# A change to a kernel

A Trainium2 kernel in raw Bass. Each change is traced through the code before it is run; then its result is given, and at the end why.

## The inputs

From the reference program:

~~~python
kernel_name = 'mk_gnn_preln_d1_gnn_r8_646952'
_drawn_inputs = setup_inputs
def setup_inputs(seed: int=0):
    np.random.seed(seed)
    _w = jnp.asarray
    def _rec_inputs():
        import jax
        import jax.numpy as jnp
        _gk = jax.random.key(seed)
        x = -0.000202 + 1 * jax.random.normal(jax.random.fold_in(_gk, 1), (12500, 64), jnp.float32)
        src = jax.random.randint(jax.random.fold_in(_gk, 2), (200000,), 0, 12500, jnp.int32)
        dst = jax.random.randint(jax.random.fold_in(_gk, 3), (200000,), 0, 12500, jnp.int32)
        _o = jnp.argsort(dst, stable=True)
        src = src[_o]
        dst = dst[_o]
        edge_attr_64 = -8.16379e-05 + 0.999858 * jax.random.normal(jax.random.fold_in(_gk, 12), (200000, 64), jnp.float32)
        return (x, src, dst, edge_attr_64)
    x, src, dst, edge_attr_64 = _rec_inputs()
    def _L0_gnn_setup():
        import jax, jax.numpy as jnp
        import numpy as np
        N_NODES = 12500
        N_EDGES = 200000
        IN_SIZE = 64
        OUT_SIZE = 64
        N_HEADS = 2
        NEG_SLOPE = 0.2
        BN_EPS = 1e-05
        key = jax.random.key(seed)
        ks = jax.random.split(key, 8)
        atom = jax.random.normal(ks[0], (N_NODES, IN_SIZE), dtype=jnp.float32)
        bond = jax.random.normal(ks[1], (N_EDGES, IN_SIZE), dtype=jnp.float32)
        W = jax.random.normal(ks[2], (IN_SIZE, OUT_SIZE * N_HEADS), dtype=jnp.float32) * 0.1
        attn_l = jax.random.normal(ks[3], (N_HEADS, OUT_SIZE), dtype=jnp.float32) * 0.1
        attn_r = jax.random.normal(ks[4], (N_HEADS, OUT_SIZE), dtype=jnp.float32) * 0.1
        bn_gamma = jnp.ones((OUT_SIZE,), dtype=jnp.float32)
        bn_beta = jnp.zeros((OUT_SIZE,), dtype=jnp.float32)
        src = jax.random.randint(ks[5], (N_EDGES,), 0, N_NODES, dtype=jnp.int32)
        dst = jax.random.randint(ks[6], (N_EDGES,), 0, N_NODES, dtype=jnp.int32)
        return {'atom': atom, 'bond': bond, 'W': W, 'attn_l': attn_l, 'attn_r': attn_r, 'bn_gamma': bn_gamma, 'bn_beta': bn_beta, 'src': src, 'dst': dst}
    _L0_gnn_all = _L0_gnn_setup()
    _L0_gnn_in = {k: v for k, v in _L0_gnn_all.items() if k in ('W', 'attn_l', 'attn_r', 'bn_gamma', 'bn_beta')}
    del _L0_gnn_all
    return {'x': x, 'src': src, 'dst': dst, 'edge_attr_64': edge_attr_64, 'L0_gnn_W': _L0_gnn_in['W'], 'L0_gnn_attn_l': _L0_gnn_in['attn_l'], 'L0_gnn_attn_r': _L0_gnn_in['attn_r'], 'L0_gnn_bn_gamma': _L0_gnn_in['bn_gamma'], 'L0_gnn_bn_beta': _L0_gnn_in['bn_beta']}
def setup_inputs(seed=0):
    import zlib
    import numpy as np
    out = dict(_drawn_inputs(seed))
    spreads = {'L0_gnn_bn_gamma': (1.0, 0.2), 'L0_gnn_bn_beta': (0.0, 0.1)}
    factors = {}
    for name, (base, spread) in spreads.items():
        noise = np.random.default_rng([zlib.crc32(name.encode()), seed]).standard_normal(out[name].shape)
        drawn = base * np.exp(spread * noise) if base else spread * noise
        out[name] = jnp.asarray(drawn.astype(out[name].dtype))
    for name, factor in factors.items():
        out[name] = (out[name] * factor).astype(out[name].dtype)
    return out
~~~

## The kernel

This version passes the check below. Parts that the changes do not touch are left out, as marked.

~~~python
import concourse.bass as bass
from concourse import mybir
from contextlib import ExitStack
N, E, F, H = 12500, 200000, 64, 2
P = 128
EPP = 2
GROUP = P * EPP
WIN = 32
CG = 16
CT = CG * EPP
NQ = 4
GQ, TQ = CG // NQ, CT // NQ
# ... lines 13 to 30 left out
NACC = N + WIN
# ... lines 32 to 35 left out
F1 = F + 1
# ... lines 37 to 48 left out
PRE = NZ - 6
# ... lines 50 to 55 left out
COL_G = 12
COL_FIRST = NCH
COL_BUFS = 4
COL_BATCH = 32
COL_BATCHES = (6, 1)
COL_ROUND = sum(COL_BATCHES)
def col_tiles(c):
    if c < COL_FIRST:
        return []
    return [(j, COL_G) for j in range(1 if c % 4 == 1 or c == NCH - 1 else EPP)]
def cols_upto(c):
    return sum(len(col_tiles(i)) for i in range(c + 1))
def col_batches_upto(c):
    n = cols_upto(c) * P // COL_BATCH
    return n - n // COL_ROUND, n // COL_ROUND
def row_tiles(c):
    if c < ROW_FIRST:
        return []
    if c == NCH - 1:
        return [(0, NGR - 1 - c * CG)]
    m = c - ROW_FIRST
    return [(EPP - 1, CG - 1)] if (m + 1) * ROW_SHARE // ROW_SPAN > m * ROW_SHARE // ROW_SPAN else []
ROW_CHUNKS = [c for c in range(NCH) if row_tiles(c)]
def rows_of_tile(c, j, g):
    return min(P, E - (c * CG + g) * GROUP - j * P)
def rows_due(n):
    return sum(rows_of_tile(c, *row_tiles(c)[0]) for c in ROW_CHUNKS[n % ROW_BUFS:n + 1:ROW_BUFS])
ZIN = NZ - 1
def z_upto(c):
    return max(0, min(c - LAG + 1 + 2 * (c == NCH - 1), ZIN))
def gnn_kernel(nc, x, src, dst, ea, w_l, gb_l, src_l, src_q, src_c, dst_l, dst_pad, dst_n, dst_r, base_l, base_q, base_o, ea_t, out):
    f32, i32, u8 = mybir.dt.float32, mybir.dt.int32, mybir.dt.uint8
    ALU, ACT, AX = mybir.AluOpType, mybir.ActivationFunctionType, mybir.AxisListType
    def view(ap, dims, off=0):
        return bass.AP(ap.tensor, ap.offset + off, [list(ap.ap[0])] + [list(d) for d in dims])
    with ExitStack() as ctx:
        def sb(name, shape, dt=f32):
            return ctx.enter_context(nc.sbuf_tensor(name, shape, dt))
        def sem(name):
            return ctx.enter_context(nc.semaphore(name))
        h_tab = nc.dram_tensor("h_tab", (N, FH), f32, kind="Internal").ap()
        er_tab = nc.dram_tensor("er_tab", ((EW_ROWS + WIN) * H,), f32, kind="Internal").ap()
        hT_tab = nc.dram_tensor("hT_tab", (F, N), f32, kind="Internal").ap()
        state_tab = nc.dram_tensor("state_tab", (N, SROW), f32, kind="Internal").ap()
        acc = sb("acc", [P, H, NACC])
        accf = acc[:, :, :].rearrange("p h n -> p (h n)")
        GS, ES, BS = CT * FH, CT * F1, CG // 2 * GROUP
        XR = GS + ES + BS
        work = sb("work", [P, XR + NZ * NR * F])
        assert XR <= NZ * NR * F and (NCH - 1) % 2 == 0 and EPP * NH == N
        gat = [view(work[:, :], [[CG * FH, EPP], [FH, CG], [1, FH]], i * XR) for i in range(2)]
        edge = [view(work[:, :], [[CG * F1, EPP], [F1, CG], [1, F1]], i * XR + GS) for i in range(2)]
        bt = [view(work[:, :], [[GROUP, CG // 2], [1, GROUP]], i * XR + GS + ES) for i in range(2)]
        xres = view(work[:, :], [[NR * F, NZ], [1, NR * F]], XR)
        zT = view(accf, [[NP_, NZ], [1, NP_]])
        Z_IN = NZ - 5
        HALF = F // H
        CP = P - HALF
        hT_cols = view(acc[CP:P, 0, :], [[NACC, H], [1, N]])
        onehot = sb("onehot", [P, CT, WIN])
        scaled = sb("scaled", [P, CT, H, WIN])
        ohT_i = sb("ohT_i", [P, NB4, GROUP], i32)
        ohT = ohT_i[:, :, :].bitcast(f32)
        srcI = sb("srcI", [P, NCH, EPP, CG], i32)
        rel_i = sb("rel_i", [P, NCH, EPP, CG], i32)
        rel = rel_i[:, :, :, :].bitcast(f32)
        er_run = sb("er_run", [P, NOG, WIN, H])
        er_idx = sb("er_idx", [P, NOG], i32)
        er_all = sb("er_all", [P, NOG * OWC])
        er_st = sb("er_st", [P, NB4, H, CG])
        own = sb("own", [P, NB4, CG])
        elh = sb("elh", [P, 2, EPP, H, CG])
        offs = sb("offs", [P, P], i32)
        coffs, coffs_t, coffs_u = (sb(n, [P, EPP * P], i32) for n in ("coffs", "coffs_t", "coffs_u"))
        row_tile = sb("row_tile", [P, ROW_BUFS, FH])
        cols = sb("cols", [P, COL_BUFS, H, P])
        col_w = sb("col_w", [P, H, H, CG])
        raw_mv = sb("raw_mv", [P, 2, EPP, CG])
        ident = sb("ident", [P, P])
        ones = sb("ones", [P, P])
        iota_i = sb("iota_i", [P, WIN], i32)
        part_i = sb("part_i", [P, 1], i32)
        part = sb("part", [P, 1])
        zero1 = sb("zero1", [P, 1])
        wlr = sb("wlr", [P, 2 * H])
        wlr2 = sb("wlr2", [P, EPP * 2 * H])
        wpair = sb("wpair", [P, CG // 2, H, CG])
        wb = sb("wb", [P, H, F])
        flag = sb("flag", [P, 1], i32)[BP:BP + 1]
        flag_n = sb("flag_n", [P, 2])[BP:BP + 1]
        wz = sb("wz", [F1, H, F1])
# ... lines 147 to 149 left out
        sdif = sb("sdif", [R2, GROUP])
        pT = sb("pT", [R2, GROUP])
# ... lines 152 to 164 left out
        head_in = sb("head_in", [1, H, CG + 1])
        carry = sb("carry", [R2, 2, R2])
        cin, cout = (carry[0:1, i, :].rearrange("p (h g) -> p h g", h=H) for i in range(2))
        cc = sb("cc", [R2, 2, R2])
        fmax = sb("fmax", [1, H, 1])
        fdif = sb("fdif", [1, H])
        fexp = sb("fexp", [1, H])
# ... lines 172 to 200 left out
        zrow = lend((EW_ROWS + WIN - N) * H)[0:1]
# ... lines 202 to 230 left out
        g_e, g_prod, g_s, g_diag, g_sb = piece(F1), piece(F), piece(H), piece(H, GT), piece(H, GT)
        g_mx, g_dif, g_ex, g_u = piece(H), piece(2 * H), piece(2 * H), piece(H, F1)
# ... lines 233 to 235 left out
        p_m = ctx.enter_context(nc.psum_tensor("p_m", [P, 512], f32))
# ... lines 237 to 241 left out
        fb_ps = p_m[0:F1, 64:64 + H]
        tgt = p_m[:, 128:128 + NCH * NB4]
        iota = p_m[:, 512 - WIN:512]
# ... lines 245 to 310 left out
        v_steps = sem("v_steps")
# ... lines 312 to 320 left out
        open_diff = sem("open_diff")
        open_exp = sem("open_exp")
        open_all = sem("open_all")
        diff_ok = sem("diff_ok")
        p_ok = sem("p_ok")
        p_turned = sem("p_turned")
        scaled_ok = sem("scaled_ok")
        sums_made = sem("sums_made")
        sums_added = sem("sums_added")
# ... lines 330 to 369 left out
        def base_regs(c, g0, g1, which=mybir.EngineType.DVE):
# ... lines 371 to 379 left out
        def sum_home(c, g):
            if c < NCH - 1:
                return po[g // 8], (g % 8) * H * WIN
            return (po[0], po[1], pt[1], p_s)[g // 4], (g % 4) * H * WIN
# ... lines 384 to 398 left out
        h_bytes = h_tab.rearrange("n f -> (n f)").bitcast(u8)
# ... lines 400 to 408 left out
        def z_turned(b):
            return z_bank(b)[:, NR * H * F1:NR * H * F1 + NP_]
# ... lines 411 to 425 left out
        def _(sp):
            sp.dma_start(srcI[:, 0:RAW], src_l[:, 0:RAW]).then_inc(src0_in, 16)
            sp.dma_start(srcI[:, RAW:NCH], src_l[:, RAW:NCH]).then_inc(src_in, 16)
            sp.dma_start(drw_i[0:RP], bass.AP(dst_pad.tensor, 1, [[GROUP, RP], [RP * GROUP, RG], [1, GW]])).then_inc(drw_in, 16)
# ... lines 430 to 443 left out
            sp.dma_start(base_b, bass.AP(base_l.tensor, 0, [[0, P], [1, NGP]])).then_inc(base_in, 16)
            for a in range(CG // NB4):
                sp.dma_start(base_4[a * WIN:(a + 1) * WIN].rearrange("p c b -> p (c b)"),
                             bass.AP(base_q.tensor, a * NCH * NB4, [[0, WIN], [1, NCH * NB4]])).then_inc(base_in, 16)
# ... lines 448 to 462 left out
            sp.dma_start(er_tab[N * H:(EW_ROWS + WIN) * H].rearrange("(p e) -> p e", p=1), zrow[:, :]).then_inc(ertab_in, 16)
# ... lines 464 to 468 left out
            def load_rows(c, part):
                b0 = sum(BATCHES) * (c - ROW_FIRST + 1) + part * BATCHES[0]
                for n, r0 in batches[b0:b0 + BATCHES[part]]:
                    if n >= ROW_BUFS:
                        sp.wait_ge(e_ok, NQ * (ROW_CHUNKS[n - ROW_BUFS] + 1))
                    for p, r in enumerate(far_regs(ROW_CHUNKS[n], r0, r0 + BATCH), r0):
                        sp.dma_start(row_tile[p:p + 1, n % ROW_BUFS, :].bitcast(u8),
                                     h_bytes[bass.ds(r, FH * 4)].rearrange("(o f) -> o f", o=1)
# ... lines 477 to 486 left out
            for c in range(1, NCH):
# ... lines 488 to 493 left out
                if c >= ROW_FIRST - 1:
                    sp.wait_ge(p_turned, c)
                    load_rows(c, 1)
            sp.wait_ge(zT_ok, Z_IN)
            sp.dma_start(zT[F:P, 0:Z_IN, :], view(acc[0:F, 1, :], [[NP_, Z_IN], [1, NP_]])).then_inc(z_packed, 16)
# ... lines 499 to 503 left out
            with if_flag(sp, ENG.SP):
# ... lines 505 to 507 left out
                with sp.Fori(0, E // GT) as i:
                    sp.wait_ge(q_free, i + 1)
                    for t, sm, a in ((g_src, q_src, src), (g_dst, q_dst, dst)):
                        sp.dma_start(t, a[bass.ds(i * GT, GT)].rearrange("(p o) -> p o", o=1)).then_inc(sm, 16)
                    row = dst[bass.ds(i * GT, GT)]
                    sp.dma_start(g_row_i, row.rearrange("(o e) -> o e", o=1).broadcast_to([GT, GT])).then_inc(q_row, 16)
                    sp.dma_start(g_ea, ea[bass.ds(i * GT, GT), :]).then_inc(q_ea, 16)
                sp.wait_ge(q_free, E // GT + 1)
                with sp.Fori(0, N // GT) as b:
                    sp.wait_ge(q_state_turned, b + 1)
                    sp.dma_start(g_old, state_tab[bass.ds(b * GT, GT), :]).then_inc(q_state_in, 16)
# ... lines 519 to 524 left out
        def _(pool):
            nc.gpsimd.iota(part_i[:, :], [[1, 1]], base=0, channel_multiplier=1).then_inc(const_ok, 1)
            nc.gpsimd.memset(ident[:, :], 0.0).then_inc(const_ok, 1)
            nc.gpsimd.iota(iota_i[:, :], [[1, WIN]], base=0, channel_multiplier=0).then_inc(const_ok, 1)
            pool.wait_ge(const_ok, 3)
            nc.gpsimd.affine_select(out=ident[:, :], in_=ident[:, :], compare_op=ALU.not_equal, fill=1.0, base=0,
                                    pattern=[[-1, P]], channel_multiplier=1).then_inc(ident_ok, 1)
            nc.gpsimd.iota(due_all[:, 0:NCH - LAG - 1], [[ZBL, NCH - LAG - 1]], base=ZBL, channel_multiplier=0
                           ).then_inc(const_ok, 1)
            c = NCH - 1
            nc.gpsimd.iota(due_all[:, c - LAG:c - LAG + 1], [[0, 1]], base=ZBL * z_upto(c), channel_multiplier=0
                           ).then_inc(const_ok, 1)
            def keep_step(c, at):
                if c >= LEAD:
                    keep_step_late(c, at)
                elif c == RAW + 2:
                    if at == 7:
                        pool.wait_ge(sums_made, 2 * (c - 2))
                    elif at == 16:
                        pool.wait_ge(p_turned, c - 1)
                    elif at == 27:
                        pool.wait_ge(p_turned, c)
                elif c == RAW + 1:
                    if at == 4:
                        pool.wait_ge(scores_made, c - 2)
                    elif at == 11:
                        pool.wait_ge(p_turned, c - 2)
                    elif at == 19:
                        pool.wait_ge(sums_made, 2 * (c - 2))
                    elif at == 27:
                        pool.wait_ge(p_turned, c - 1)
                elif c == RAW:
                    if at == 15:
                        pool.wait_ge(own_turned, 1)
                    elif at == 22:
                        pool.wait_ge(er_added, 1)
                    elif at == 28:
                        pool.wait_ge(e_ok, NQ * RAW)
                elif c == RAW - 1 and 3 <= at <= 24 and at % 3 == 0:
                    pool.wait_ge(hT_ok, len(HT) - (25 - at) // 2)
            def keep_step_late(c, at):
                last = c == NCH - 1
                if at == 1:
                    pool.wait_ge(sums_made, 2 * (c - 1))
                elif at == (13 if last else 17):
                    pool.wait_ge(p_turned, c - (c == LEAD or last))
                elif last and at == 22:
                    pool.wait_ge(sums_made, 2 * c)
            def gather(c, k):
# ... lines 574 to 576 left out
                for n, (j, g) in enumerate(tiles_of(c, k), EPP * GQ * k):
                    keep_step(c, n)
                    row = gat[q][:, j, g, 0:F] if c < RAW else gat[q][:, j, g, :]
                    pool.indirect_dma_start(out=row, out_offset=None, in_=x if c < RAW else h_tab,
                                            in_offset=bass.IndirectOffsetOnAxis(ap=srcI[:, c, j, g:g + 1], axis=0)
# ... lines 582 to 590 left out
            for q in range(NOG):
                n = min(P, NGP - q * P)
                pool.indirect_dma_start(out=er_run[0:n, q].rearrange("p n h -> p (n h)"), out_offset=None, in_=er_runs,
                                        in_offset=bass.IndirectOffsetOnAxis(ap=er_idx[0:n, q:q + 1], axis=0)
# ... lines 595 to 601 left out
            with if_flag(pool, ENG.Pool):
# ... lines 603 to 605 left out
                at = bass.IndirectOffsetOnAxis
                pool.wait_ge(q_init, 1)
                nc.gpsimd.affine_select(out=g_below, in_=ones[0:GT, 0:GT], compare_op=ALU.is_gt, fill=0.0, base=0,
                                        pattern=[[-1, GT]], channel_multiplier=1).then_inc(q_free, 1)
                pool.wait_ge(q_cleared, 16)
                with pool.Fori(0, E // GT) as i:
                    wait_for(q_src, 16)
                    pool.indirect_dma_start(out=g_h, out_offset=None, in_=h_tab,
                                            in_offset=at(ap=g_src, axis=0)).then_inc(q_h, 16)
                    wait_for(q_dst, 16)
                    pool.indirect_dma_start(out=g_er, out_offset=None, in_=er_tab.rearrange("(n h) -> n h", h=H),
                                            in_offset=at(ap=g_dst, axis=0)).then_inc(q_er, 16)
                    pool.indirect_dma_start(out=g_old, out_offset=None, in_=state_tab,
                                            in_offset=at(ap=g_dst, axis=0)).then_inc(q_old, 16)
                    wait_for(q_new, 1)
                    pool.indirect_dma_start(out=state_tab, out_offset=at(ap=g_to, axis=0), in_=g_new, in_offset=None,
# ... lines 622 to 625 left out
        def _(act):
# ... lines 627 to 665 left out
            root(2)
            keep_h(0)
            root(3)
            for i in range(1, len(QS)):
                for n in HT_OF[i]:
                    if n == len(HT) - 2:
                        raw_squares(0)
                    evacuate(n)
                keep_h(i)
            raw_roots(0)
            act.wait_ge(er_rounds, len(HT))
            act.wait_ge(hrow_ok, len(QS))
            act.wait_ge(odd_ok, 1)
            for a, b in CLEAR[0:3]:
                nc.scalar.activation(accf[0:F1, a:b], view(zero1[0:F1, :], [[0, b - a]]), ACT.Copy).then_inc(acc_zeroed, 1)
            raw_squares(1)
            raw_roots(1)
            act.wait_ge(lent_free, 1)
            act.wait_ge(htab_in, 32)
            act.wait_ge(ertab_in, 48)
            for a, b in CLEAR[3:]:
                nc.scalar.activation(accf[0:F1, a:b], view(zero1[0:F1, :], [[0, b - a]]), ACT.Copy).then_inc(acc_zeroed, 1)
            def z_keep(b, turned, kept):
                act.wait_ge(turned, b + 1)
                nc.scalar.activation(zT[:, b, :], z_turned(b), ACT.Copy).then_inc(kept, 1)
            def z_keep_halves(b):
                act.wait_ge(zT_made, b + 1)
                for r in range(NR):
                    kept = nc.scalar.activation(acc[0:F, r, b * NP_:(b + 1) * NP_], z_turned(b)[r * F:(r + 1) * F], ACT.Copy)
                kept.then_inc(zT_ok, 1)
            def load_cols(c):
                b0 = COL_ROUND * (c - COL_FIRST + 2)
                for cc, j, r0 in col_batches[b0:b0 + COL_BATCHES[0]]:
                    n = cols_upto(cc - 1) + j
                    if n >= COL_BUFS:
                        act.wait_ge(cols_read, n - COL_BUFS + 1)
                    for i, r in enumerate(col_regs(cc, j * P + r0, j * P + r0 + COL_BATCH, ENG.Activation), r0):
                        copied = nc.scalar.activation(view(cols[0:HALF, n % COL_BUFS, 0, i:i + 1], [[P, H]]),
                                                      view(acc[CP:P, 0, bass.ds(r, 1)], [[NACC, H]]), ACT.Copy)
                    copied.then_inc(cols_ok, 1)
            def chunk(c):
                if c == NCH - 1:
                    z_keep(NZ - 5, zT_made, zT_ok)
                if c == NCH - 1:
                    z_keep(NZ - 4, zT_made, zT_ok)
                act.wait_ge(open_diff, c + 1)
                if c:
                    act.wait_ge(open_all, c)
                nc.scalar.activation(fexp[:, :], fdif[:, :], ACT.Exp).then_inc(open_exp, 1)
                act.wait_ge(diff_ok, c + 1)
                if c:
                    act.wait_ge(p_turned, c)
                nc.scalar.activation(pT[:, :], sdif[:, :], ACT.Exp).then_inc(p_ok, 1)
                if c < NCH - 1:
                    for b in z_seen(c):
                        z_keep_halves(b)
                if COL_FIRST - 2 <= c < NCH - 2:
                    load_cols(c)
            def root_table():
                act.wait_ge(open_all, NCH)
                nc.scalar.activation(fexp[:, 0:1], ones[0:1, 0:1], ACT.Sqrt).then_inc(root_warm, 1)
            def closing():
                chunk(NCH - 1)
                for b in range(NZ - 3, NZ):
                    if b == NZ - 1:
                        root_table()
                        act.wait_ge(last_read, 1)
                    z_keep(b, zT_made, zT_ok)
            act.wait_ge(coffs_ok, 1)
            act.wait_ge(cols_table_in, 32)
            for c in range(NCH - 1):
                chunk(c)
            with if_flag(act, ENG.Activation):
                closing()
                with act.Fori(0, E // GT) as i:
                    act.wait_ge(q_diff, i + 1)
                    nc.scalar.activation(g_ex, g_dif, ACT.Exp).then_inc(q_exp, 1)
                act.wait_ge(z_packed, 16)
                for b in range(NZ):
                    z_keep(b, r_turned, r_kept)
                root_table()
            with act.Else():
                closing()
            act.wait_ge(bn_step, 2)
            nc.scalar.activation(col[:, STD], col[:, VAR], ACT.Sqrt, bias=eps1[:, :]).then_inc(bn_root, 1)
            act.wait_ge(z_packed, 16)
            act.wait_ge(bn_ok, 1)
            for b0, b1 in AFF:
                part_z = view(accf, [[NZ, NP_], [1, b1 - b0]], b0)
                nc.scalar.activation(part_z, part_z, ACT.Identity, bias=col[:, SHIFT], scale=col[:, SCALE]).then_inc(z_normed, 1)
            for i, (b0, b1) in enumerate(OUT):
                act.wait_ge(y_ok, 1 + [t1 for _, t1 in TURN].index(b1))
                act.dma_start(y_rows[PS[1]:NP_, b0:b1], xres[PS[1]:NP_, b0:b1]).then_inc(out_in, 16)
        @block.tensor
        def _(pe):
            mm = nc.tensor.matmul
            def z_block(b, made, kept):
                before = [a for a in range(b) if z_bank(a) is z_bank(b)]
                if before:
                    pe.wait_ge(kept, before[-1] + 1)
                for r in range(NR):
                    for hd in range(H):
                        c0 = (r * H + hd) * F1
                        m = mm(z_bank(b)[0:NP_, c0:c0 + F1], view(acc[0:F1, hd, 0:1], [[NR, NP_]], b * ZBL + r),
# ... lines 770 to 788 left out
            def er_of(n):
                pe.wait_ge(hT_ok, n + 1)
                for i in range(*HT[n]):
                    m = mm(p_s[0:NP_, i * EPP * 2 * H:(i + 1) * EPP * 2 * H], hT(n)[:, i - HT[n][0], :], wlr2[:, :],
# ... lines 793 to 796 left out
            for i in range(H):
                m = mm(wb_ps[:, i * F:(i + 1) * F], wB[:, i, :], ident[0:F, 0:F], start=True, stop=True)
            m.then_inc(wl_turned, 1)
            er_table()
            def turn(c, k):
# ... lines 802 to 809 left out
                for j in range(EPP):
                    for i in range(2):
                        at = (j * 2 + i) * P
                        m = nc.tensor.transpose(pt[n % 2][:, at:at + P], bt[c % 2][:, 2 * k + i, j * P:(j + 1) * P], ident[:, :])
                        if (j, GQ * k + 2 * i) in col_tiles(c):
                            for h in range(H):
                                m = mm(pt[n % 2][:, at + h * HALF:at + (h + 1) * HALF],
# ... lines 817 to 819 left out
            def bond_scores(c):
                if c:
                    pe.wait_ge(scores_ok, c)
                for i in range(CG // 2):
                    m = mm(sT_ps, wpair[:, i, :, :].rearrange("p h g -> p (h g)"), bt[c % 2][:, i, :],
                           start=(i == 0), stop=False, skip_group_check=True)
                m.then_inc(bond_scored, 1)
            def col_scores(c):
                for j, g in col_tiles(c):
                    for i in range(H):
                        m = mm(sT_ps[:, j * P:(j + 1) * P], col_w[0:HALF, i, :, :].rearrange("p h g -> p (h g)"),
# ... lines 831 to 833 left out
            def own_turn():
                pe.wait_ge(own_in, 16 * NOG)
                for q in range(NOG):
                    n, cs = min(P, NGP - q * P), min(OC, NCH - q * OC)
                    for a in range(CG // NB4):
                        for hd in range(H):
                            c0 = q * OWC + hd * OC * NB4
                            m = mm(po[0][a * WIN:(a + 1) * WIN, c0:c0 + cs * NB4], er_run[0:n, q, :, hd],
                                   view(ident[0:n, :], [[CG, cs], [1, NB4]], a * NB4), start=True, stop=True)
                m.then_inc(own_turned, 1)
            def near_scores(c):
                pe.wait_ge(near_ok, c + 1)
                for b in range(NB4):
                    m = mm(sT_ps, er_st[:, b, :, :].rearrange("p h g -> p (h g)"), ohT[:, b, :], start=False, stop=False,
                           skip_group_check=True)
                m.then_inc(er_added, 1)
            def far_scores(c):
                pe.wait_ge(elh_ok, NQ * (c + 1))
                for j in range(EPP):
                    m = mm(sT_ps[:, j * P:(j + 1) * P], elh[:, c % 2, j, :, :].rearrange("p h g -> p (h g)"), ident[:, :],
                           start=False, stop=True, skip_group_check=True)
                m.then_inc(scores_made, 1)
            pe.wait_ge(hT_ok, len(HT))
            turn(0, 0)
            turn(0, 1)
            pe.wait_ge(er_ok, 1)
            bond_scores(0)
            turn(0, 2)
            turn(0, 3)
            pe.wait_ge(odd_ok, 1)
            mm(odd_ps, ones[0:RP, :], odd_n[0:RP, 0:1], start=True, stop=True).then_inc(odd_sum, 1)
            turn(1, 0)
            turn(1, 1)
            own_turn()
            near_scores(0)
            turn(1, 2)
            turn(1, 3)
            def chunk(c):
                new_z = range(z_upto(c - 1), z_upto(c)) if c >= LAG else range(0)
                if c == NCH - 1:
                    pe.wait_ge(sums_added, 2 * c)
                    z_block(NZ - 4, z_made, zT_ok)
                    z_turn(NZ - 5, z_ok, zT_made)
                far_scores(c)
                for b in z_seen(c) if c < NCH - 1 else [NZ - 4]:
                    z_turn(b, z_ok, zT_made)
                if c == NCH - 1:
                    pe.wait_ge(e_ok, NQ * c + NQ - 1)
                    z_block(NZ - 3, z_made, zT_ok)
                    z_block(NZ - 2, z_made, zT_ok)
                if RAW <= c + 1 < NCH:
                    turn(c + 1, 0)
                    turn(c + 1, 1)
                    bond_scores(c + 1)
                pe.wait_ge(open_exp, c + 1)
                mm(fb_ps, ones[0:1, 0:F1], fexp[:, :], start=True, stop=True).then_inc(open_all, 1)
                pe.wait_ge(p_ok, c + 1)
                for j in range(EPP):
                    m = nc.tensor.transpose(p_e[:, :, j, :], pT[:, j * P:(j + 1) * P], ident[0:R2, 0:R2])
                m.then_inc(p_turned, 1)
                if RAW <= c + 1 < NCH:
                    turn(c + 1, 2)
                if c == NCH - 2:
                    for b in new_z:
                        pe.wait_ge(sums_added, 2 * c)
                        z_block(b, z_made, zT_ok)
                if c == NCH - 1:
                    z_turn(NZ - 3, z_ok, zT_made)
                    pe.wait_ge(zT_ok, NZ - 3)
                pe.wait_ge(e_ok, NQ * (c + 1))
                for i, (g0, g1) in enumerate(sums_of(c)):
                    if g0 == 0 or c == NCH - 1:
                        pe.wait_ge(scaled_ok, c + 1 + i)
                    if c and g0 % 8 == 0:
                        pe.wait_ge(sums_added, 2 * (c - 1) + g0 // 8 + 1)
                    for g in range(g0, g1):
                        bank, w0 = sum_home(c, g)
                        for j in range(EPP):
                            m = mm(bank[0:F1, w0:w0 + H * WIN], edge[c % 2][:, j, g, :],
                                   scaled[:, j * CG + g, :, :].rearrange("p h w -> p (h w)"),
                                   start=(j == 0), stop=(j == EPP - 1))
                    m.then_inc(sums_made, 1)
                if c + 1 < NCH:
                    if c + 1 < RAW:
                        bond_scores(c + 1)
                    near_scores(c + 1)
                if RAW <= c + 1 < NCH:
                    turn(c + 1, 3)
                    col_scores(c + 1)
                if c < NCH - 2:
                    for b in new_z:
                        pe.wait_ge(sums_added, 2 * c)
                        z_block(b, z_made, zT_ok)
            def closing():
                chunk(NCH - 2)
                chunk(NCH - 1)
                pe.wait_ge(sums_added, SUMS)
                z_block(NZ - 1, z_made, zT_ok)
                z_turn(NZ - 2, z_ok, zT_made)
                z_turn(NZ - 1, z_ok, zT_made)
            for c in range(NCH - 2):
                chunk(c)
            with if_flag(pe, ENG.PE):
                closing()
                with pe.Fori(0, E // GT) as i:
                    pe.wait_ge(q_diag, i + 1)
                    mm(p_s[0:GT, 0:H * GT], ones[0:GT, 0:GT], g_diag.rearrange("p h e -> p (h e)"),
                       start=True, stop=True).then_inc(q_scores, 1)
                    pe.wait_ge(q_terms, i + 1)
                    mm(p_m[0:GT, 0:H * F1], g_same, g_u.rearrange("p h f -> p (h f)"),
                       start=True, stop=True).then_inc(q_sum, 1)
                pe.sem_inc(q_state_turned, 1)
                with pe.Fori(0, N // GT) as b:
                    pe.wait_ge(q_state_in, b * 16 + 16)
                    pe.wait_ge(q_state_ok, b + 1)
                    for hd in range(H):
                        m = mm(p_r[0:F1, hd * GT:(hd + 1) * GT], g_old[:, H + hd * F1:H + (hd + 1) * F1],
# ... lines 951 to 959 left out
            mm(p_s[:, 0:2], fold[:, 0, :], col[:, BOTH], start=True, stop=True)
            mm(p_s[:, 2:3], fold[:, 1, :], col[:, 0:1], start=True, stop=True).then_inc(bn_sum, 1)
# ... lines 962 to 970 left out
        def _(dve):
            v = nc.vector
            done = [v_steps, 0]
            def step(ins):
                done[1] += 1
                ins.then_inc(done[0], 1)
                dve.wait_ge(done[0], done[1])
# ... lines 978 to 980 left out
            def signal(s):
                dve.sem_inc(s, 1)
            step(v.memset(ones[:, :], 1.0))
# ... lines 984 to 992 left out
            for r in range(CG // NB4):
                step(v.memset(view(own[r * WIN:(r + 1) * WIN, 0, :], [[CG + 1, NB4]], r * NB4), 1.0))
# ... lines 995 to 998 left out
            step(v.memset(head_in[:, :, CG:CG + 1], -BIG))
            for q in range(2):
                step(v.memset(edge[q][:, :, :, F:F1], 1.0))
# ... lines 1002 to 1035 left out
            def centred(c):
# ... lines 1037 to 1041 left out
                step(v.tensor_tensor(h, h, view(far_m, per_row), ALU.subtract))
                signal(raw_centred)
            def normalised(c):
# ... lines 1045 to 1048 left out
                signal(raw_var)
# ... lines 1050 to 1058 left out
            def centre(i):
# ... lines 1060 to 1063 left out
                step(v.tensor_tensor(tln[0:NP_, b0:b1], xln[0:NP_, b0:b1],
                                     view(ln_m[0:NP_, b0:b1], [[1, b1 - b0], [0, F]]), ALU.subtract))
                signal(ln_centred)
            def variance(i):
# ... lines 1068 to 1071 left out
                signal(ln_var)
            def normed(i):
# ... lines 1074 to 1078 left out
                signal(h_ok)
# ... lines 1080 to 1092 left out
            signal(wr_ok)
# ... lines 1094 to 1103 left out
            for hd in range(H):
                step(v.tensor_copy(wz[0:F, hd, 0:F], Wd[0:F, hd * F:(hd + 1) * F]))
                step(v.memset(wz[F:F1, hd, F:F1], 1.0))
# ... lines 1107 to 1112 left out
            for a in range(CG // NB4):
                w = slice(a * WIN, (a + 1) * WIN)
                step(v.tensor_scalar(tgt[w], base_4[w].rearrange("p c b -> p (c b)"), part[w], float(-a * WIN),
# ... lines 1116 to 1119 left out
            step(v.tensor_tensor(wide[0:RP], drw_i[0:RP, :, GROUP - 1], drw_i[0:RP, :, 0], ALU.subtract))
            step(v.tensor_scalar(wide[0:RP], wide[0:RP], float(WIN), None, ALU.is_ge))
            step(v.tensor_reduce(odd_n[0:RP, 1:2], wide[0:RP], AX.X, ALU.add))
            step(v.tensor_tensor(odd_n[0:RP, 0:1], odd_n[0:RP, 0:1], odd_n[0:RP, 1:2], ALU.add))
            signal(odd_ok)
# ... lines 1125 to 1129 left out
            signal(er_ok)
# ... lines 1131 to 1134 left out
            step(v.tensor_tensor(rel, rel_i[:, :, :, :], view(base_b, [[CG, NCH], [0, EPP], [1, CG]]), ALU.subtract))
# ... lines 1136 to 1149 left out
            def make_onehot(c):
                step(v.tensor_tensor(onehot[:, :, :], view(iota, [[0, CT], [1, WIN]]),
                                     view(rel[:, c], [[1, CT], [0, WIN]]), ALU.is_equal))
# ... lines 1153 to 1160 left out
            signal(offs_ok)
# ... lines 1162 to 1172 left out
            signal(flag_ok)
            signal(lent_free)
# ... lines 1175 to 1190 left out
            step(v.tensor_tensor(fold[:, 1, :], ident[:, :], fold[:, 0, :], ALU.subtract))
# ... lines 1192 to 1197 left out
            step(v.tensor_tensor(t, t, u, ALU.subtract))
# ... lines 1199 to 1203 left out
            signal(coffs_ok)
            def z_block(b, made, read, turned):
# ... lines 1206 to 1208 left out
                step(v.tensor_scalar(rden[0:NP_], view(z, [[H * F1, NR], [F1, H]], F), 1e-30, float(H), ALU.max, ALU.mult))
                step(v.reciprocal(rden[0:NP_], rden[0:NP_]))
                step(v.tensor_tensor(n, view(z, [[H * F1, NR], [F1, H], [1, F]]),
# ... lines 1212 to 1215 left out
            def z_stat(b, kept):
                dve.wait_ge(kept, b + 1)
                at = b * BN6 + (3 if b >= PRE else 0)
                also(v.bn_stats(stats[:, at:at + BN6], zT[:, b, :]))
            def z_stat_halves(b):
                dve.wait_ge(zT_ok, b + 1)
                at = b * BN6 + (3 if b >= PRE else 0)
                for r in range(NR):
                    also(v.bn_stats(stats[r * F:(r + 1) * F, at:at + BN6], acc[0:F, r, b * NP_:(b + 1) * NP_]))
# ... lines 1225 to 1230 left out
            def load_cols(c, i):
                if c == COL_FIRST - 2:
                    dve.wait_ge(cols_table_in, 32)
                b0 = COL_ROUND * (c - COL_FIRST + 2) + COL_BATCHES[0] + i
                for cc, j, r0 in col_batches[b0:b0 + 1]:
                    n = cols_upto(cc - 1) + j
                    if n >= COL_BUFS:
                        dve.wait_ge(cols_read, n - COL_BUFS + 1)
                    for i, r in enumerate(col_regs(cc, j * P + r0, j * P + r0 + COL_BATCH, ENG.DVE), r0):
                        copied = v.tensor_copy(view(cols[0:HALF, n % COL_BUFS, 0, i:i + 1], [[P, H]]),
                                               view(acc[CP:P, 0, bass.ds(r, 1)], [[NACC, H]]))
                    copied.then_inc(cols_dve_ok, 1)
            def chunk(c):
                last = c == NCH - 1
                if last:
                    base = last_base
                    z_block(NZ - 4, z_made, z_ok, zT_made)
                    make_e(c, NQ - 2)
                    make_e(c, NQ - 1)
                else:
                    if c >= RAW:
                        make_e(c, NQ - 1)
                    for b in z_seen(c):
                        z_block(b, z_made, z_ok, zT_made)
                    make_onehot(c)
                    base = base_regs(c, 0, 4)
                dve.wait_ge(scores_made, c + 1)
                step(v.tensor_scalar(s_low[:, :], sT_ps, NEG_SLOPE, None, ALU.mult))
                v.tensor_tensor(sL, sT_ps, s_low[:, :], ALU.max).then_inc(scores_ok, 1)
                dve.wait_ge(scores_ok, c + 1)
                also(v.tensor_tensor_scan(fw, pen[:, 0:GROUP], sL, -BIG, ALU.add, ALU.max))
                step(v.tensor_tensor_scan(view(bw, [[-1, GROUP]], GROUP - 1), view(pen[:, :], [[-1, GROUP]], GROUP),
                                          view(sL, [[-1, GROUP]], GROUP - 1), -BIG, ALU.add, ALU.max))
                step(v.tensor_copy(view(ends[:, TAILC, :], [[(HEADC - TAILC) * R2, 2], [1, 1]]),
                                   view(scans[:, :], [[1, 2], [1, 1]], GROUP - 1)))
                step(v.transpose(rows[:, :, :].rearrange("p i r -> p (i r)"), ends[:, :, :].rearrange("p i r -> p (i r)")))
                def rw(i, hd):
                    return rows[0:1, i, hd * CG:(hd + 1) * CG]
                for hd in range(H):
                    also(v.tensor_tensor_scan(tail_in[:, hd, 1:CG + 1], rw(LINKF, hd), rw(TAILC, hd),
                                              tail_in[:, hd, 0:1], ALU.add, ALU.max))
                    (step if hd else also)(v.tensor_tensor_scan(view(head_in[:, hd, :], [[-1, CG]], CG - 1),
                                              view(rw(LINKB, hd), [[-1, CG]], CG - 1),
                                              view(rw(HEADC, hd), [[-1, CG]], CG - 1), -BIG, ALU.add, ALU.max))
                also(v.tensor_tensor(cin, tail_in[:, :, 0:CG],
                                     rows[0:1, CONNF, :].rearrange("p (h g) -> p h g", h=H), ALU.add))
                step(v.tensor_tensor(cout, head_in[:, :, 1:CG + 1],
                                     rows[0:1, CONNB, :].rearrange("p (h g) -> p h g", h=H), ALU.add))
                step(v.tensor_tensor(fmax[:, :, :], cin[:, :, 0:1], head_in[:, :, 0:1], ALU.max))
                step(v.tensor_tensor(fdif[:, :], cin[:, :, 0], fmax[:, :, 0], ALU.subtract))
                signal(open_diff)
                also(v.transpose(cc[:, :, :].rearrange("p i r -> p (i r)"), carry[:, :, :].rearrange("p i r -> p (i r)")))
                step(v.tensor_tensor(mx_ps, fw, bw, ALU.max))
                step(v.scalar_tensor_tensor(mx_ps, pen_first[:, :], cc[:, 0, 0:1], mx_ps, ALU.add, ALU.max))
                step(v.scalar_tensor_tensor(mx[:, :], pen_last[:, :], cc[:, 1, 0:1], mx_ps, ALU.add, ALU.max))
                v.tensor_tensor(sdif[:, :], sL, mx[:, :], ALU.subtract).then_inc(diff_ok, 1)
                if last:
                    z_block(NZ - 3, z_made, z_ok, zT_made)
                else:
                    also(v.tensor_copy(tail_in[:, :, 0:1], tail_in[:, :, CG:CG + 1]))
                    base += base_regs(c, 4, 8)
                if RAW <= c + 1 < NCH:
                    make_e(c + 1, 0)
                if last:
                    z_stat(NZ - 5, zT_ok)
                dve.wait_ge(p_turned, c + 1)
                if c:
                    dve.wait_ge(sums_made, 2 * c)
                if last:
                    for g0, g1 in sums_of(c):
                        for j in range(EPP):
                            t0, n = j * CG + g0, g1 - g0
                            part_ok = v.tensor_tensor(scaled[:, t0:t0 + n, :, :], view(onehot[:, t0:t0 + n, :], [[WIN, n], [0, H], [1, WIN]]),
                                                      view(p_m[:, t0:t0 + 1], [[1, n], [CT, H], [0, WIN]]), ALU.mult)
                        part_ok.then_inc(scaled_ok, 1)
                    z_stat(NZ - 4, zT_ok)
                    z_stat(NZ - 3, zT_ok)
                else:
                    v.tensor_tensor(scaled[:, :, :, :], view(onehot[:, :, :], [[WIN, CT], [0, H], [1, WIN]]),
                                    view(p_m[:, 0:H * CT], [[1, CT], [CT, H], [0, WIN]]), ALU.mult).then_inc(scaled_ok, 1)
                    base += base_regs(c, 8, CG)
                if c + 1 < NCH:
                    make_near(c + 1)
                if c == NCH - 2:
                    dve.wait_ge(scaled_ok, c + 1)
                    make_onehot(c + 1)
                    z_block(NZ - 5, z_made, z_ok, zT_made)
                for b in z_seen(c) if not last else []:
                    z_stat_halves(b)
                if RAW <= c + 1 < NCH - 1:
                    make_e(c + 1, 1)
                if c + 1 < NCH:
                    penalties(c + 1)
                if c == 0:
                    dve.wait_ge(acc_zeroed, len(CLEAR))
                dve.wait_ge(open_all, c + 1)
                at = acc[0:F1, :, bass.ds(base[0], 1)]
                if c:
                    dve.wait_ge(sums_added, 2 * c)
                also(v.tensor_tensor(at, at, fb_ps.unsqueeze(2), ALU.mult))
                for i, (g0, g1) in enumerate(sums_of(c)):
                    dve.wait_ge(sums_made, 2 * c + i + 1)
                    for g in range(g0, g1):
                        at = acc[0:F1, :, bass.ds(base[g], WIN)]
                        bank, w0 = sum_home(c, g)
                        added = v.tensor_tensor(at, at, bank[0:F1, w0:w0 + H * WIN].rearrange("p (h w) -> p h w", h=H),
                                                ALU.add)
                        if i and g == g0:
                            added.wait_op(sums_added, 2 * c + i, "sem-ge")
                        else:
                            added.wait_op(done[0], done[1], "sem-ge")
                        if g + 1 < g1:
                            also(added)
                        else:
                            added.then_inc(sums_added, 1)
                    if i < COL_BATCHES[1] and COL_FIRST - 2 <= c < NCH - 2:
                        load_cols(c, i)
                    if g1 == 8 and RAW <= c + 1 < NCH:
                        make_e(c + 1, 2 if c + 1 < NCH - 1 else 1)
            def closing():
                last_base[:] = base_regs(NCH - 1, 0, CG)
                pre_stats()
                chunk(NCH - 2)
                chunk(NCH - 1)
                z_block(NZ - 2, z_made, z_ok, zT_made)
                z_block(NZ - 1, z_made, z_ok, zT_made)
                z_stat(NZ - 2, zT_ok)
                dve.wait_ge(zT_made, NZ)
                v.bn_stats(stats[:, (NZ - 1) * BN6 + 3:NZ * BN6 + 3], z_turned(NZ - 1)).then_inc(last_read, 1)
            for i in range(2):
                dve.wait_ge(hT_out[i], 32 * len(HT[i::4]))
            for c in range(NCH - 2):
                chunk(c)
            reached = done[1]
            with if_flag(dve, ENG.DVE):
                closing()
                def run(_):
                    dve.drain()
                run(v.memset(g_init[:, 0:H], -BIG))
                run(v.memset(g_init[:, H:SROW], 0.0))
                run(v.memset(g_e[:, F:F1], 1.0))
                signal(q_init)
                with dve.Fori(0, E // GT) as i:
                    dve.wait_ge(q_row, i * 16 + 16)
                    dve.wait_ge(q_old, i * 16 + 16)
                    run(v.tensor_copy(g_dstf, g_dst))
                    run(v.tensor_copy(g_row, g_row_i))
                    run(v.tensor_scalar(g_same, g_row, g_dstf, None, ALU.is_equal))
                    run(v.tensor_scalar(g_apart, g_row, g_dstf, -BIG, ALU.not_equal, ALU.mult))
                    dve.wait_ge(q_free, i + 1)
# ... lines 1381 to 1394 left out
                    signal(q_diag)
# ... lines 1396 to 1401 left out
                    run(v.tensor_tensor(g_dif[:, 0:H], g_s, g_mx, ALU.subtract))
                    run(v.tensor_tensor(g_dif[:, H:2 * H], g_old[:, 0:H], g_mx, ALU.subtract))
                    signal(q_diff)
# ... lines 1405 to 1407 left out
                    signal(q_terms)
                    run(v.tensor_copy(g_new[:, 0:H], g_mx))
                    dve.wait_ge(q_sum, i + 1)
                    for hd in range(H):
                        c0 = H + hd * F1
                        run(v.scalar_tensor_tensor(g_new[:, c0:c0 + F1], g_old[:, c0:c0 + F1], g_ex[:, H + hd:H + hd + 1],
                                                   p_m[0:GT, hd * F1:(hd + 1) * F1], ALU.mult, ALU.add))
                    signal(q_new)
                signal(q_state_ok)
                dve.wait_ge(zT_ok, NZ)
                dve.wait_ge(z_packed, 16)
                with dve.Fori(0, N // GT) as b:
                    dve.wait_ge(q_state_turned, b + 2)
                    run(v.tensor_copy(acc[0:F1, :, bass.ds(b * GT, GT)],
                                      p_r[0:F1, 0:H * GT].rearrange("p (h n) -> p h n", h=H)))
                    signal(q_state_ok)
                signal(q_done)
# ... lines 1425 to 1452 left out
def kernel(**inputs):
# ... lines 1454 to 1476 left out
    lay["dst_n"] = _np.broadcast_to(dst_p[1:1 + EPAD].reshape(NCH, CG // NB4, 1, NB4 * GROUP),
                                    (NCH, CG // NB4, WIN, NB4 * GROUP)).reshape(NCH, P, NB4 * GROUP)
# ... lines 1479 to 1496 left out
~~~

## The check

Each version is built for the chip and then run in the instruction-level simulator with its race detector on. The run must end, and the outputs must be finite and agree with the reference within bounds. A version can fail by a data race, a semaphore race, a deadlock, NaN or inf, wrong values, a read of memory that it has not written, or a refusal by the build. The simulator fills memory that was never written with NaN and refuses most reads of bytes that still belong to an earlier tile.

## Change 1, to the kernel above

~~~diff
--- before.py
+++ after.py
@@ -98,6 +98,7 @@
         hT_tab = nc.dram_tensor("hT_tab", (F, N), f32, kind="Internal").ap()
         state_tab = nc.dram_tensor("state_tab", (N, SROW), f32, kind="Internal").ap()
         acc = sb("acc", [P, H, NACC])
+        acc_bytes = acc[:, :, :].bitcast(u8)
         accf = acc[:, :, :].rearrange("p h n -> p (h n)")
         GS, ES, BS = CT * FH, CT * F1, CG // 2 * GROUP
         XR = GS + ES + BS
@@ -1331,7 +1332,7 @@
                 for i, (g0, g1) in enumerate(sums_of(c)):
                     dve.wait_ge(sums_made, 2 * c + i + 1)
                     for g in range(g0, g1):
-                        at = acc[0:F1, :, bass.ds(base[g], WIN)]
+                        at = acc_bytes[0:F1, :, bass.ds(base[g], WIN * 4)].bitcast(f32)
                         bank, w0 = sum_home(c, g)
                         added = v.tensor_tensor(at, at, bank[0:F1, w0:w0 + H * WIN].rearrange("p (h w) -> p h w", h=H),
                                                 ALU.add)
~~~

### Trace

1. Hunk 1 adds the name `acc_bytes`, a u8 view of the existing SBUF tensor `acc` of shape [P, H, NACC]. NACC = 12500 + 32 = 12532, so the view is [128, 2, 50128]. Hunk 2 changes the DVE accumulator operand `at`, both input and output of the window add. It was 32 f32 columns at `base[g]`; it becomes 128 u8 columns at `base[g]`, cast back to f32. No PSUM bank, semaphore or allocation changes.

2. Hunk 1: does the view name different storage or need space? `acc[:, :, :].bitcast(u8)` is the same storage. It adds no allocation or instruction and closes there.

3. Hunk 2, shape. 128 bytes are 32 f32 values, so `at` is [65, 2, 32]. The PSUM operand `bank[0:F1, w0:w0 + H * WIN]`, rearranged, is also [65, 2, 32]. The head step is 50128 bytes, or 12532 floats, a whole number. One input is in PSUM and one in SBUF, as the Trainium skill allows for VectorE. Shape and memory close.

4. Hunk 2, unit of the start. What does `base[g]` count? Its definition, `base_regs`, is left out. Its unit is still fixed by the unchanged neighbour in the same chunk: `at = acc[0:F1, :, bass.ds(base[0], 1)]`, an index into the f32 tensor. The removed line used the same registers with the same element unit. Thus `base[g]` counts nodes. The byte view needs `4 * base[g]`; the diff passes `base[g]`, and no printed line in the hunk multiplies it.

5. Trips by hand. There are 200000 edges over 12500 nodes, about 16 per node, so a 256-edge group advances about 16 nodes. Taking a group at base 0, byte 0 is column 0 and the result is right. For a group starting at node 17, the intended start is byte 68; the new start is byte 17, inside column 4. In a middle trip with base 6250, the intended byte is 25000 and the new byte 6250, in column 1562. Near the end, base 12480 reaches bytes 12480 to 12607, columns 3120 to 3151. Only about the first quarter of each head's row receives sums.

6. Is any access out of bounds? The greatest legal element base is about 12500, so the byte range ends near 12628, below 50128. Bounds close this suspicion.

7. Alignment. Bases come from sorted random node numbers and are not kept to multiples of four. The Trainium skill requires an fp32 operand to start at a multiple of 4, and says a register-held start is not checked by the ISA assert or the compiler back end; what silicon does with a misaligned one is untried. How the builder's cast treats a register start in a byte slice is not visible, so a refusal remains possible but is not established.

8. What do the bytes hold if the start is used literally? Consecutive windows are 128 bytes wide and advance about 16 bytes, so they overlap heavily and at differing remainders modulo 4. A window at byte 17 writes floats across word boundaries. One at byte 34 re-reads those bytes one byte later, so a low mantissa byte becomes the next value's sign and exponent. Over 65 partitions, two heads and hundreds of groups, exponent 255 and huge values are practically certain. They are fed back by `at, at, ..., ALU.add` and later read by PE through `acc[0:F1, hd, 0:1]`. The `1e-30` guard bounds only the denominator; it does not remove NaN or inf from the sums that are divided by it.

9. If instead the cast rounded the start down to a word, would values be right? Then column `base // 4` is updated, while the fold at `base[0]` and the z blocks still use real node columns. Most nodes would hold zero sums. That path is finite and wrong, so neither reading rescues the result.

10. Ordering. The adds keep `added.wait_op(...)` and `sums_made`, so DVE's own chain stays ordered. PE's `z_block` reads early columns after `sums_added` reaches `2 * c`, while DVE's chunk c adds now land at low columns. They may meet a block already being read, a possible race. LAG and ZBL are left out, so its chunk is not fixed. Byte corruption can begin in chunk 0, before any z block.

11. Ranking: the unscaled byte start is certain on every schedule. Its first consequence should be NaN or inf from misaligned overlapping floats. Finite wrong sums follow if the start is rounded; a builder refusal and a later race remain less supported. The forecast is failure by non-finite values.

Verdict before the run: it produces NaN or inf (chance of passing: 6 in 100).

### Result

The version failed with a data race.

~~~text
RaceCondition: Single-core race (core 0)
READ(acc) without proper synchronization with prior op WRITE(acc) which is DVE instruction #296, but this READ is only synchronized with DVE instructions through #286.
Prior Instruction I-12529 : DVE TensorTensor wait:S[v_steps]>=246 out=[dt.float32@acc_set:R[DVE_tmp_12534][[25064, 65], [12532, 2], [1, 32]]] in=[dt.float32@acc_set:R[DVE_tmp_12534][[25064, 65], [12532, 2], [1, 32]], dt.float32@po0_set:[[512, 65], [1, 64]]] op=AluOpType.add  update:S[v_steps]++1
Current Instruction I-6995 :  PE Matmult wait:S[sums_added]>=4 out=[dt.float32@p_q_set:[[512, 125], [1, 65]]] in=[dt.float32@wz_set:[[130, 65], [1, 65]], dt.float32@acc_set:[[25064, 65], [2, 125]]] start_tensor_calc=True stop_tensor_calc=True tile_size=(128, 128) tile_position=(0, 0) 
~~~

## Trying a fix

Steps 4 and 10 found it: `base[g]`, a column number, is used as a byte start, so the DVE add on `acc` (I-12529) lands in low columns. The PE read of [2, 125] columns (I-6995), after `sums_added` >= 4, collides there. The start must be four times `base[g]`.

~~~diff
--- before.py
+++ after.py
@@ -1333,5 +1333,5 @@
                     dve.wait_ge(sums_made, 2 * c + i + 1)
                     for g in range(g0, g1):
-                        at = acc_bytes[0:F1, :, bass.ds(base[g], WIN * 4)].bitcast(f32)
+                        at = acc_bytes[0:F1, :, bass.ds(base[g] * 4, WIN * 4)].bitcast(f32)
                         bank, w0 = sum_home(c, g)
                         added = v.tensor_tensor(at, at, bank[0:F1, w0:w0 + H * WIN].rearrange("p (h w) -> p h w", h=H),
~~~

Byte `4 * base[g]` is column `base[g]`, so each add again covers the 32 columns that the waits on `sums_added` were written for. A base of 12500 ends at byte 50128, exactly the row's length. The remaining risk is the build: the product of a register value may need one more register beside those already held, and the cast must divide the start back to a column. Both are likely to be accepted. Chance of passing: 82 in 100.

The patched version passed the check.

The run confirms that the build accepts the product and that the scaled start removes the race; it does not test other ways of scaling, and the patched version was not run on a chip. The patch cures the fault and keeps the byte view, with no order added. That `base[g]` counts columns is read from the removed line and from the slice at `base[0]`, since `base_regs` is left out. In the cause, "[2, 125] columns" means step 2, count 125. No other printed slice of `acc_bytes` needs mending.

## Why change 1 failed

The deciding rule, from the message and the code, is that a write by one engine and an access by another to the same bytes need an order. Before the change, `pe.wait_ge(sums_added, 2 * c)` sufficed because chunk c writes later columns than the block being read: disjoint addresses, not a semaphore, kept those writes off the read. In the message, 4 is `2 * c` at c = 2; which block is read there depends on `LAG`, which is left out. A chip would be harmed too: sums go to wrong nodes, and the Trainium skill says engines run unsynchronized.

The trace in hindsight. Step 11 went wrong. Step 8 called NaN or huge values "practically certain" only for the case that the start is used literally. Step 11 dropped that condition, although step 7 had left the cast's handling open. The message does not show whether the start was rounded, and no NaN was reported before the race.

Step 10 had the actual mechanism, but step 11 left "a later race" among the less supported outcomes, after step 10 had noted that "LAG and ZBL are left out". The printed code allowed more: PE reads a low block after `sums_added` >= `2 * c` only, while the DVE adds of chunk c may be outstanding. Step 5's quarter addresses advance about 64 columns per chunk against about 256 nodes completed, so late writes fall back among blocks that PE reads. This overlap exists under either reading of the cast, so it deserved rank above a result that depends on one reading.

Steps 4 and 5, on the unscaled start, stand: the patched version scales just that start and passes.

To carry over. When a dynamic slice moves to a view of another element size, such as bytes, check that its start is scaled as well as its length. Then test whether the shifted writes enter regions that another engine reads under a wait covering only earlier writes.
